# A change to a kernel

A Trainium2 kernel in Tile. Each change is traced through the code before it is run; then its result is given, and at the end why.

## The inputs

From the reference program:

~~~python
kernel_name = 'mk_macaron_d1_jaxref_r8_c379bd'
def setup_inputs(seed: int=0):
    np.random.seed(seed)
    _w = jnp.asarray
    def _L0_attn_setup():
        import jax, jax.numpy as jnp
        import numpy as np
        import math
        DIM = 128
        NUM_HEADS = 16
        HEAD_DIM = DIM // NUM_HEADS
        MAX_BIAS = 8.0
        SCALE = HEAD_DIM ** (-0.5)
        def _alibi_slopes(n):
            def pow2(n):
                start = 2.0 ** (-2.0 ** (-(math.log2(n) - 3)))
                return [start * start ** i for i in range(n)]
            if math.log2(n).is_integer():
                return pow2(n)
            c = 2 ** math.floor(math.log2(n))
            return pow2(c) + _alibi_slopes(2 * c)[0::2][:n - c]
        def _rotate_half(t):
            t1, t2 = jnp.split(t, 2, axis=-1)
            return jnp.concatenate([-t2, t1], axis=-1)
        key = jax.random.key(seed)
        k1, k2, k3, k4 = jax.random.split(key, 4)
        B, N, C = (2, 256, DIM)
        x = jax.random.normal(k1, (B, N, C), dtype=jnp.float32)
        qkv_w = jax.random.normal(k2, (3 * C, C), dtype=jnp.float32) * C ** (-0.5)
        proj_w = jax.random.normal(k3, (C, C), dtype=jnp.float32) * C ** (-0.5)
        proj_b = jax.random.normal(k4, (C,), dtype=jnp.float32) * 0.01
        slopes = jnp.asarray(np.array(_alibi_slopes(NUM_HEADS), dtype=np.float32))
        return {'x': x, 'qkv_w': qkv_w, 'proj_w': proj_w, 'proj_b': proj_b, 'slopes': slopes}
    _L0_attn_in = _L0_attn_setup()
    def _L0_ffn_setup():
        import jax, jax.numpy as jnp
        import numpy as np
        D = 128
        F = 352
        E = 8
        TOP_K = 2
        key = jax.random.key(seed)
        ks = jax.random.split(key, 6)
        std = 0.02
        x = jax.random.normal(ks[0], (2, 256, D), dtype=jnp.float32)
        router_w = jax.random.normal(ks[1], (D, E), dtype=jnp.float32) * std
        w1 = jax.random.normal(ks[2], (E, D, F), dtype=jnp.float32) * std
        v1 = jax.random.normal(ks[3], (E, D, F), dtype=jnp.float32) * std
        w2 = jax.random.normal(ks[4], (E, F, D), dtype=jnp.float32) * std
        bias = jnp.zeros((D,), dtype=jnp.float32)
        return {'x': x, 'router_w': router_w, 'w1': w1, 'v1': v1, 'w2': w2, 'bias': bias}
    _L0_ffn_in = _L0_ffn_setup()
    _d = {'L0_attn_x': _L0_attn_in['x'], 'L0_attn_qkv_w': _L0_attn_in['qkv_w'], 'L0_attn_proj_w': _L0_attn_in['proj_w'], 'L0_attn_proj_b': _L0_attn_in['proj_b'], 'L0_attn_slopes': _L0_attn_in['slopes'], 'L0_ffn_router_w': _L0_ffn_in['router_w'], 'L0_ffn_w1': _L0_ffn_in['w1'], 'L0_ffn_v1': _L0_ffn_in['v1'], 'L0_ffn_w2': _L0_ffn_in['w2'], 'L0_ffn_bias': _L0_ffn_in['bias']}
    _x0 = _d['L0_attn_x']
    _d['L0_attn_x'] = jax.random.normal(jax.random.fold_in(jax.random.key(seed), 1), (8, 256, 128), dtype=_x0.dtype)
    del _x0
    return _d
~~~

## The kernel

This version passes the check below.

~~~python
from contextlib import ExitStack
import concourse.bass as bass
import concourse.tile as tile
from concourse import mybir
from concourse.masks import make_identity
from concourse._compat import with_exitstack
F32 = mybir.dt.float32
I32 = mybir.dt.int32
AF = mybir.ActivationFunctionType
ALU = mybir.AluOpType
AX = mybir.AxisListType
P = 128
D = 128
E = 8
F = 352
FC = [(0, 128), (128, 128), (256, 96)]
NB, SEQ = 8, 256
NBLK = 4
TT = 4
TB = TT * P
H, HD = 16, 8
LN_EPS = 1e-5
LAG = 2
@with_exitstack
def tile_macaron(
    ctx: ExitStack,
    tc: tile.TileContext,
    x: bass.AP,
    qkv_wT: bass.AP,
    proj_wT: bass.AP,
    proj_b: bass.AP,
    slopes: bass.AP,
    router_w: bass.AP,
    w1: bass.AP,
    v1: bass.AP,
    w2: bass.AP,
    bias: bass.AP,
    rope: bass.AP,
    out: bass.AP,
):
    nc = tc.nc
    xf = x.rearrange("b (n p) d -> p (b n) d", p=P)
    of = out.rearrange("b (n p) d -> p (b n) d", p=P)
    const = ctx.enter_context(tc.tile_pool(name="const", bufs=1))
    res = ctx.enter_context(tc.tile_pool(name="res", bufs=1))
    work = ctx.enter_context(tc.tile_pool(name="work", bufs=2))
    PS = bass.MemoryType.PSUM
    ps_a = ctx.enter_context(tc.tile_pool(name="ps_a", bufs=4, space=PS))
    ps_b = ctx.enter_context(tc.tile_pool(name="ps_b", bufs=2, space=PS))
    ps_c = ctx.enter_context(tc.tile_pool(name="ps_c", bufs=2, space=PS))
    xs0 = []
    for b in range(NBLK):
        t = res.tile([P, TT, D], F32, tag=f"x0_{b}", name=f"x0_{b}")
        nc.sync.dma_start(t, xf[:, b * TT : (b + 1) * TT, :])
        xs0.append(t)
    rw = const.tile([P, E], F32, name="rw")
    nc.scalar.dma_start(rw, router_w)
    w1s = const.tile([P, E, F], F32, name="w1s")
    v1s = const.tile([P, E, F], F32, name="v1s")
    w2s = const.tile([P, E, len(FC), D], F32, name="w2s")
    hb = const.tile([P, D], F32, name="hb")
    pb = const.tile([P, D], F32, name="pb")
    sl = const.tile([P, H], F32, name="sl")
    for e in range(E):
        nc.sync.dma_start(w1s[:, e, :], w1[e])
        nc.scalar.dma_start(v1s[:, e, :], v1[e])
        nc.sync.dma_start(
            w2s[:, e, 0:2, :], w2[e, 0:256, :].rearrange("(c p) d -> p c d", p=P)
        )
        nc.scalar.dma_start(w2s[:96, e, 2, :], w2[e, 256:F, :])
        if e == 0:
            nc.scalar.dma_start(hb, bias.partition_broadcast(P))
    qkvT = const.tile([P, 3 * D], F32, name="qkvT")
    nc.sync.dma_start(qkvT, qkv_wT)
    pwT = const.tile([P, D], F32, name="pwT")
    nc.sync.dma_start(pwT, proj_wT)
    cs = const.tile([P, 2, 2, 2, HD], F32, name="cs")
    nc.sync.dma_start(cs, rope.rearrange("(n p) a b d -> p n a b d", p=P))
    nc.sync.dma_start(pb, proj_b.partition_broadcast(P))
    nc.sync.dma_start(sl, slopes.partition_broadcast(P))
    ident = const.tile([P, P], F32, name="ident")
    make_identity(nc, ident)
    eps = const.tile([P, 1], F32, name="eps")
    nc.vector.memset(eps, LN_EPS)
    tri = const.tile([P, E, E], F32, name="tri")
    nc.gpsimd.memset(tri, 1.0)
    nc.gpsimd.affine_select(
        out=tri, in_=tri, compare_op=ALU.is_gt, fill=0.0, base=0,
        pattern=[[1, E], [-1, E]], channel_multiplier=0,
    )
    qkpad = []
    for i in range(2):
        t = const.tile([P, 2, H, 32], F32, tag=f"qkp{i}", name=f"qkp{i}")
        nc.gpsimd.memset(t, 0.0)
        qkpad.append(t)
    alibi = const.tile([P, H, 2, SEQ], F32, name="alibi")
    def build_alibi():
        di = work.tile([P, 2, SEQ], I32, tag="di", name="di", bufs=1)
        nc.gpsimd.iota(di, pattern=[[-P, 2], [1, SEQ]], base=0, channel_multiplier=-1)
        df = work.tile([P, 2, SEQ], F32, tag="df", name="df", bufs=1)
        nc.vector.tensor_copy(df, di)
        nc.vector.tensor_scalar(df, df, 0.0, None, ALU.min)
        for h in range(H):
            nc.gpsimd.tensor_scalar(
                alibi[:, h, :, :], df, sl[:, h : h + 1], 8.0, ALU.mult, ALU.mult
            )
            yield
    def run(*gens):
        for g in gens:
            for _ in g:
                pass
    def ln_stats(xt, tag):
        st = work.tile([P, TT, 6], F32, tag="st", name=f"st_{tag}")
        mv = work.tile([P, TT, 2], F32, tag="mv", name=f"mv_{tag}", bufs=4)
        for t in range(TT):
            nc.vector.bn_stats(st[:, t, :], xt[:, t, :])
            nc.vector.bn_aggr(mv[:, t, :], st[:, t, :])
        rs = work.tile([P, TT], F32, tag="rs", name=f"rs_{tag}", bufs=4)
        nc.scalar.activation(rs, mv[:, :, 1], AF.Sqrt, bias=eps)
        return mv, rs
    def ln_apply(xt, stats, xn, xnT, tag):
        mv, rs = stats
        nc.vector.reciprocal(rs, rs)
        for t in range(TT):
            nc.vector.tensor_scalar(
                xn[:, t, :], xt[:, t, :], mv[:, t, 0:1], rs[:, t : t + 1],
                ALU.subtract, ALU.mult,
            )
        yield
        pt = ps_b.tile([P, TB], F32, tag="B", name=f"lnT_{tag}")
        for t in range(TT):
            nc.tensor.transpose(pt[:, t * P : (t + 1) * P], xn[:, t, :], ident)
        yield
        nc.scalar.copy(xnT, pt)
        yield
    def route(xnT, wt, tag):
        pl = ps_c.tile([P, TT, E], F32, tag="C", name=f"rl_{tag}")
        for t in range(TT):
            nc.tensor.matmul(pl[:, t, :], xnT[:, t * P : (t + 1) * P], rw, start=True, stop=True)
        yield
        mx = work.tile([P, TT], F32, tag="r_mx", name=f"r_mx_{tag}")
        sc = work.tile([P, TT, E], F32, tag="r_sc", name=f"r_sc_{tag}")
        sm = work.tile([P, TT], F32, tag="r_sm", name=f"r_sm_{tag}")
        full = [P, TT, E]
        nc.vector.tensor_reduce(mx, pl, AX.X, ALU.max)
        nc.vector.tensor_tensor(sc, pl, mx.unsqueeze(2).to_broadcast(full), ALU.subtract)
        nc.scalar.activation(sc, sc, AF.Exp)
        yield
        nc.vector.tensor_reduce(sm, sc, AX.X, ALU.add)
        nc.vector.reciprocal(sm, sm)
        nc.vector.tensor_tensor(sc, sc, sm.unsqueeze(2).to_broadcast(full), ALU.mult)
        yield
        quad = [P, TT, E, E]
        other = sc.unsqueeze(2).to_broadcast(quad)
        own = sc.unsqueeze(3).to_broadcast(quad)
        gt = work.tile(quad, F32, tag="r_gt", name=f"r_gt_{tag}")
        eq = work.tile(quad, F32, tag="r_eq", name=f"r_eq_{tag}")
        nc.vector.tensor_tensor(gt, other, own, ALU.is_gt)
        nc.vector.tensor_tensor(eq, other, own, ALU.is_equal)
        nc.vector.tensor_tensor(eq, eq, tri.unsqueeze(1).to_broadcast(quad), ALU.mult)
        yield
        nc.vector.tensor_tensor(gt, gt, eq, ALU.add)
        rank = work.tile(full, F32, tag="r_rank", name=f"r_rank_{tag}")
        nc.vector.tensor_reduce(rank, gt, AX.X, ALU.add)
        nc.vector.scalar_tensor_tensor(wt, rank, 1.5, sc, ALU.is_lt, ALU.mult)
        yield
    def ffn_in(i, b):
        return dict(
            xn=res.tile([P, TT, D], F32, tag=f"xn_{b}", name=f"xn{i}_{b}"),
            xnT=res.tile([P, TB], F32, tag=f"xnT_{b}", name=f"xnT{i}_{b}"),
            wt=res.tile([P, TT, E], F32, tag=f"wt_{b}", name=f"wt{i}_{b}"),
            xb=res.tile([P, TT, D], F32, tag=f"xb_{b}", name=f"xb{i}_{b}"),
        )
    def ffn_prep(i, b, xt, stats, io):
        nc.gpsimd.tensor_tensor(
            io["xb"], xt, hb.unsqueeze(1).to_broadcast([P, TT, D]), ALU.add
        )
        yield from ln_apply(xt, stats, io["xn"], io["xnT"], f"f{i}_{b}")
        yield from route(io["xnT"], io["wt"], f"f{i}_{b}")
    def scaled(i, b, e, io):
        xw = work.tile([P, TT, D], F32, tag="xw", name=f"xw{i}_{b}_{e}")
        nc.gpsimd.tensor_tensor(
            xw, io["xn"], io["wt"][:, :, e].unsqueeze(2).to_broadcast([P, TT, D]), ALU.mult
        )
        yield
        pt = ps_b.tile([P, TB], F32, tag="B", name=f"xwT{i}_{b}_{e}")
        for t in range(TT):
            nc.tensor.transpose(pt[:, t * P : (t + 1) * P], xw[:, t, :], ident)
        xwT = work.tile([P, TB], F32, tag="xwT", name=f"xwTs{i}_{b}_{e}")
        nc.scalar.copy(xwT, pt)
        yield xwT
    def ffn(i, ios, post, side):
        units = [(b, e) for b in range(NBLK) for e in range(E)]
        ahead = {}
        def start(n):
            if n < len(units):
                b, e = units[n]
                ahead[n] = scaled(i, b, e, ios[b])
                next(ahead[n])
        pend, posts, yts = [], [], {}
        def second():
            b, e, c, ht = pend.pop(0)
            n = FC[c][1]
            nc.tensor.matmul(
                yts[b], w2s[:n, e, c, :], ht[:n, :],
                start=(e == 0 and c == 0), stop=(e == E - 1 and c == len(FC) - 1),
            )
            if e == E - 1 and c == len(FC) - 1:
                posts.append(post(b, yts.pop(b)))
        start(0)
        xwT = next(ahead.pop(0))
        start(1)
        for n, (b, e) in enumerate(units):
            io = ios[b]
            nxt = None
            if e == 0:
                yts[b] = ps_c.tile([P, TB], F32, tag="C", name=f"yT{i}_{b}")
            for c, (f0, fn) in enumerate(FC):
                pg = ps_a.tile([P, TB], F32, tag="A", name=f"g{i}_{b}_{e}_{c}")
                pv = ps_a.tile([P, TB], F32, tag="A", name=f"v{i}_{b}_{e}_{c}")
                nc.tensor.matmul(
                    pg[:fn, :], w1s[:, e, f0 : f0 + fn], io["xnT"], start=True, stop=True
                )
                nc.tensor.matmul(
                    pv[:fn, :], v1s[:, e, f0 : f0 + fn], xwT, start=True, stop=True
                )
                gs = work.tile([P, TB], F32, tag="mid", name=f"gs{i}_{b}_{e}_{c}", bufs=4)
                nc.scalar.activation(gs[:fn, :], pg[:fn, :], AF.Gelu)
                ht = work.tile([P, TB], F32, tag="wide", name=f"ht{i}_{b}_{e}_{c}", bufs=9)
                nc.vector.tensor_tensor(ht[:fn, :], gs[:fn, :], pv[:fn, :], ALU.mult)
                pend.append((b, e, c, ht))
                if c == 1 and n + 1 < len(units):
                    nxt = next(ahead.pop(n + 1))
                if len(pend) > LAG:
                    second()
                for g in list(posts):
                    if next(g, "end") == "end":
                        posts.remove(g)
                side()
            start(n + 2)
            xwT = nxt
        while pend:
            second()
        run(*posts)
    def ffn_sum(i, b, yT, xb, to):
        ys = work.tile([P, TB], F32, tag="ys", name=f"ys{i}_{b}")
        nc.scalar.activation(ys, yT, AF.Copy, scale=0.5)
        yield
        pt = ps_b.tile([P, TT, D], F32, tag="B", name=f"yt{i}_{b}")
        for t in range(TT):
            nc.tensor.transpose(pt[:, t, :], ys[:, t * P : (t + 1) * P], ident)
        yield
        nc.vector.tensor_tensor(to, pt, xb, ALU.add)
        yield
    ios = [ffn_in(0, b) for b in range(NBLK)]
    nc.vector.tensor_scalar(hb, hb, 0.5, None, ALU.mult)
    stats = [ln_stats(xs0[b], f"f0_{b}") for b in range(NBLK)]
    for b in range(NBLK):
        run(ffn_prep(0, b, xs0[b], stats[b], ios[b]))
    x1b, an = {}, {}
    def post1(b, yT):
        x1 = work.tile([P, TT, D], F32, tag="x1", name=f"x1_{b}")
        yield from ffn_sum(0, b, yT, ios[b]["xb"], x1)
        x1b[b] = res.tile([P, TT, D], F32, tag=f"xb_{b}", name=f"x1b_{b}")
        an[b] = res.tile([P, TB], F32, tag=f"xnT_{b}", name=f"anT_{b}")
        nc.gpsimd.tensor_tensor(
            x1b[b], x1, pb.unsqueeze(1).to_broadcast([P, TT, D]), ALU.add
        )
        st = ln_stats(x1, f"a_{b}")
        yield
        xn = work.tile([P, TT, D], F32, tag="an", name=f"an_{b}")
        yield from ln_apply(x1, st, xn, an[b], f"a_{b}")
    seqs = {}
    def att_prep(s):
        blk, off = s // 2, (s % 2) * SEQ
        qT = work.tile([P, 4, SEQ], F32, tag="qT", name=f"qT_{s}")
        kT = work.tile([P, 4, SEQ], F32, tag="kT", name=f"kT_{s}")
        vs = work.tile([P, 2, D], F32, tag="vs", name=f"vs_{s}", bufs=3)
        seqs[s] = (qT, kT, vs)
        pads = []
        for t in range(2):
            pq = ps_c.tile([P, 3 * D], F32, tag="C", name=f"qkv_{s}_{t}")
            nc.tensor.matmul(
                pq, an[blk][:, off + t * P : off + (t + 1) * P], qkvT, start=True, stop=True
            )
            yield
            nc.scalar.copy(vs[:, t, :], pq[:, 2 * D :])
            qk = pq[:, : 2 * D].rearrange("p (a h d) -> p a h d", a=2, d=HD)
            t1 = work.tile([P, 2, H, HD], F32, tag="t1", name=f"t1_{s}_{t}")
            t2 = work.tile([P, 2, H, HD], F32, tag="t2", name=f"t2_{s}_{t}")
            def tab(i, d0, d1):
                return cs[:, t, i, :, d0:d1].unsqueeze(2).to_broadcast([P, 2, H, d1 - d0])
            h2 = HD // 2
            nc.vector.tensor_tensor(t1, qk, tab(0, 0, HD), ALU.mult)
            nc.vector.tensor_tensor(t2[:, :, :, 0:h2], qk[:, :, :, h2:HD], tab(1, 0, h2), ALU.mult)
            nc.vector.tensor_tensor(t2[:, :, :, h2:HD], qk[:, :, :, 0:h2], tab(1, h2, HD), ALU.mult)
            pad = qkpad[t]
            nc.gpsimd.tensor_tensor(pad[:, :, :, 0:HD], t1, t2, ALU.add)
            pads.append(pad)
            yield
        for a, dst in ((0, qT), (1, kT)):
            for g2 in range(2):
                pt = ps_b.tile([P, 2, SEQ], F32, tag="B", name=f"qkT_{s}_{a}_{g2}")
                for gi in range(2):
                    g = g2 * 2 + gi
                    for t in range(2):
                        nc.tensor.transpose(
                            pt[:, gi, t * P : (t + 1) * P],
                            pads[t][:, a, g * 4 : (g + 1) * 4, :].rearrange("p h d -> p (h d)"),
                            ident,
                        )
                if g2 == 0:
                    nc.scalar.copy(dst[:, 0:2, :], pt)
                else:
                    nc.vector.tensor_copy(dst[:, 2:4, :], pt)
                yield
    def scores(s, g, st):
        qT, kT, _ = seqs[s]
        ps = [
            ps_a.tile([P, 2, SEQ], F32, tag="A", name=f"s_{s}_{g}_{j}") for j in range(4)
        ]
        for qb in range(2):
            for j in range(4):
                r = slice(32 * j, 32 * j + HD)
                nc.tensor.matmul(
                    ps[j][:, qb, :], qT[r, g, qb * P : (qb + 1) * P], kT[r, g, :],
                    start=True, stop=True,
                )
        es = []
        for j in range(4):
            h = 4 * g + j
            neg = work.tile([P, 2, SEQ], F32, tag="mid", name=f"neg_{s}_{h}", bufs=4)
            ex = work.tile([P, 2, SEQ], F32, tag="wide", name=f"ex_{s}_{h}", bufs=9)
            for qb in range(2):
                nc.vector.tensor_tensor_reduce(
                    out=neg[:, qb, :], in0=ps[j][:, qb, :], in1=alibi[:, h, qb, :],
                    scale=-1.0, scalar=3.0e38, op0=ALU.add, op1=ALU.min,
                    accum_out=st["least"][:, qb, h : h + 1],
                )
                nc.scalar.activation(
                    ex[:, qb, :], neg[:, qb, :], AF.Exp,
                    bias=st["least"][:, qb, h : h + 1], scale=-1.0,
                    accum_out=st["sum"][:, qb, h : h + 1],
                )
            es.append(ex)
        return es
    def values(s, g, es, st):
        _, _, vs = seqs[s]
        if g == 0:
            st["o"] = ps_c.tile([P, 2, D], F32, tag="C", name=f"o_{s}")
        ets = []
        def tr(j):
            pt = ps_b.tile([P, 2, SEQ], F32, tag="B", name=f"eT_{s}_{g}_{j}")
            for kc in range(2):
                for qb in range(2):
                    nc.tensor.transpose(
                        pt[:, kc, qb * P : (qb + 1) * P],
                        es[j][:, qb, kc * P : (kc + 1) * P], ident,
                    )
            et = work.tile([P, 2, SEQ], F32, tag="et", name=f"et_{s}_{g}_{j}", bufs=3)
            if j == 3:
                nc.scalar.copy(et, pt)
            else:
                nc.vector.tensor_copy(et, pt)
            ets.append(et)
        def av(j):
            h = 4 * g + j
            c = slice(h * HD, (h + 1) * HD)
            for qb in range(2):
                for kc in range(2):
                    nc.tensor.matmul(
                        st["o"][:, qb, c], ets[j][:, kc, qb * P : (qb + 1) * P], vs[:, kc, c],
                        start=(kc == 0), stop=(kc == 1),
                    )
        tr(0)
        for j in range(1, 4):
            tr(j)
            av(j - 1)
        av(3)
    x2 = {}
    def att_post(s, st):
        blk, t0 = s // 2, (s % 2) * 2
        if t0 == 0:
            x2[blk] = res.tile([P, TT, D], F32, tag=f"x0_{blk}", name=f"x2_{blk}")
        rs = work.tile([P, 2, H], F32, tag="ars", name=f"ars_{s}")
        nc.vector.reciprocal(rs, st["sum"])
        o = work.tile([P, 2, D], F32, tag="o", name=f"os_{s}")
        for qb in range(2):
            nc.vector.tensor_tensor(
                o[:, qb, :].rearrange("p (h d) -> p h d", d=HD),
                st["o"][:, qb, :].rearrange("p (h d) -> p h d", d=HD),
                rs[:, qb, :].unsqueeze(2).to_broadcast([P, H, HD]), ALU.mult,
            )
        yield
        pt = ps_b.tile([P, SEQ], F32, tag="B", name=f"oT_{s}")
        for qb in range(2):
            nc.tensor.transpose(pt[:, qb * P : (qb + 1) * P], o[:, qb, :], ident)
        oT = work.tile([P, SEQ], F32, tag="oT", name=f"oTs_{s}")
        nc.scalar.copy(oT, pt)
        yield
        pp = ps_c.tile([P, 2, D], F32, tag="C", name=f"pr_{s}")
        for qb in range(2):
            nc.tensor.matmul(
                pp[:, qb, :], oT[:, qb * P : (qb + 1) * P], pwT, start=True, stop=True
            )
        nc.vector.tensor_tensor(
            x2[blk][:, t0 : t0 + 2, :], pp, x1b[blk][:, t0 : t0 + 2, :], ALU.add
        )
        yield
    ios2 = []
    def block_post(b):
        st = ln_stats(x2[b], f"f1_{b}")
        ios2.append(ffn_in(1, b))
        yield
        yield from ffn_prep(1, b, x2[b], st, ios2[b])
    alibi_gen = build_alibi()
    ffn(0, ios, post1, lambda: next(alibi_gen, None))
    run(alibi_gen)
    run(att_prep(0))
    side = []
    def advance(n):
        for _ in range(n):
            while side and next(side[0], "end") == "end":
                side.pop(0)
            if not side:
                return
    steps = [(s, g) for s in range(NB) for g in range(4)]
    pend, st = None, {}
    for s, g in steps:
        if g == 0:
            st[s] = dict(
                least=work.tile([P, 2, H], F32, tag="least", name=f"least_{s}"),
                sum=work.tile([P, 2, H], F32, tag="sum", name=f"sum_{s}"),
            )
            if s + 1 < NB:
                nxt = att_prep(s + 1)
                side.insert(0, nxt)
        es = scores(s, g, st[s])
        if pend is not None:
            ps_, pg_, pes = pend
            values(ps_, pg_, pes, st[ps_])
            if pg_ == 3:
                side.append(att_post(ps_, st[ps_]))
                if ps_ % 2 == 1:
                    side.append(block_post(ps_ // 2))
        pend = (s, g, es)
        advance(4)
        if g == 3 and s + 1 < NB:
            run(nxt)
    ps_, pg_, pes = pend
    values(ps_, pg_, pes, st[ps_])
    side.append(att_post(ps_, st[ps_]))
    side.append(block_post(ps_ // 2))
    run(*side)
    def post2(b, yT):
        y = work.tile([P, TT, D], F32, tag="y", name=f"y_{b}")
        yield from ffn_sum(1, b, yT, ios2[b]["xb"], y)
        nc.sync.dma_start(of[:, b * TT : (b + 1) * TT, :], y)
    ffn(1, ios2, post2, lambda: None)
def _rope():
    import numpy as np
    inv = (1.0 / 10000.0 ** (np.arange(0, HD, 2, dtype=np.float32) / np.float32(HD))).astype(np.float32)
    fr = (np.arange(SEQ, dtype=np.float32)[:, None] * inv[None, :]).astype(np.float64)
    sin, cos = np.sin(fr), np.cos(fr)
    cos = np.concatenate([cos, cos], axis=1)
    sin = np.concatenate([-sin, sin], axis=1)
    scale = HD ** -0.5
    table = np.stack(
        [np.stack([cos * scale, cos], axis=1), np.stack([sin * scale, sin], axis=1)], axis=1
    )
    return np.ascontiguousarray(table.astype(np.float32))
def kernel(**inputs):
    import numpy as np
    import concourse.bacc as bacc
    from concourse.bass_utils import run_bass_kernel_spmd
    nc = bacc.Bacc("TRN2", target_bir_lowering=False, num_devices=1)
    given = {k: np.asarray(v) for k, v in inputs.items()}
    laid = {
        "x": given["L0_attn_x"],
        "qkv_wT": given["L0_attn_qkv_w"].T,
        "proj_wT": given["L0_attn_proj_w"].T,
        "proj_b": given["L0_attn_proj_b"],
        "slopes": given["L0_attn_slopes"],
        "router_w": given["L0_ffn_router_w"],
        "w1": given["L0_ffn_w1"],
        "v1": given["L0_ffn_v1"],
        "w2": given["L0_ffn_w2"],
        "bias": given["L0_ffn_bias"],
        "rope": _rope(),
    }
    arrays, args = {}, []
    for name, a in laid.items():
        a = np.ascontiguousarray(a)
        arrays[f"in_{name}_dram"] = a
        args.append(
            nc.dram_tensor(
                f"in_{name}_dram", a.shape, mybir.dt.from_np(a.dtype), kind="ExternalInput"
            ).ap()
        )
    args.append(nc.dram_tensor("out_0_dram", (NB, SEQ, D), F32, kind="ExternalOutput").ap())
    with tile.TileContext(nc) as tc:
        tile_macaron(tc, *args)
    r = run_bass_kernel_spmd(nc, [arrays], core_ids=[0])
    return r.results[0]["out_0_dram"]
~~~

## The check

Each version is built for the chip and then run in the instruction-level simulator with its race detector on. The run must end, and the outputs must be finite and agree with the reference within bounds. A version can fail by a data race, a semaphore race, a deadlock, NaN or inf, wrong values, a read of memory that it has not written, or a refusal by the build. The simulator fills memory that was never written with NaN and refuses most reads of bytes that still belong to an earlier tile. Tile gives a tile its slot at its first write; tiles of one tag take their slots in the order in which the code first writes them, while other ready work may be reordered; a deadlock over slots is found when the kernel is built.

## Change 1, to the kernel above

~~~diff
--- before.py
+++ after.py
@@ -93,6 +93,12 @@
         t = const.tile([P, 2, H, 32], F32, tag=f"qkp{i}", name=f"qkp{i}")
         nc.gpsimd.memset(t, 0.0)
         qkpad.append(t)
+    vpad = []
+    for i in range(2):
+        t = const.tile([P, 2, H, 32], F32, tag=f"vp{i}", name=f"vp{i}")
+        nc.gpsimd.memset(t, 0.0)
+        nc.gpsimd.memset(t[:, :, :, HD : HD + 1], 1.0)
+        vpad.append(t)
     alibi = const.tile([P, H, 2, SEQ], F32, name="alibi")
     def build_alibi():
         di = work.tile([P, 2, SEQ], I32, tag="di", name="di", bufs=1)
@@ -255,8 +261,11 @@
     ios = [ffn_in(0, b) for b in range(NBLK)]
     nc.vector.tensor_scalar(hb, hb, 0.5, None, ALU.mult)
     stats = [ln_stats(xs0[b], f"f0_{b}") for b in range(NBLK)]
-    for b in range(NBLK):
-        run(ffn_prep(0, b, xs0[b], stats[b], ios[b]))
+    run(ffn_prep(0, 0, xs0[0], stats[0], ios[0]))
+    def beside():
+        for b in range(1, NBLK):
+            yield from ffn_prep(0, b, xs0[b], stats[b], ios[b])
+        yield from build_alibi()
     x1b, an = {}, {}
     def post1(b, yT):
         x1 = work.tile([P, TT, D], F32, tag="x1", name=f"x1_{b}")
@@ -275,7 +284,7 @@
         blk, off = s // 2, (s % 2) * SEQ
         qT = work.tile([P, 4, SEQ], F32, tag="qT", name=f"qT_{s}")
         kT = work.tile([P, 4, SEQ], F32, tag="kT", name=f"kT_{s}")
-        vs = work.tile([P, 2, D], F32, tag="vs", name=f"vs_{s}", bufs=3)
+        vs = vpad[s % 2]
         seqs[s] = (qT, kT, vs)
         pads = []
         for t in range(2):
@@ -284,7 +293,9 @@
                 pq, an[blk][:, off + t * P : off + (t + 1) * P], qkvT, start=True, stop=True
             )
             yield
-            nc.scalar.copy(vs[:, t, :], pq[:, 2 * D :])
+            nc.scalar.copy(
+                vs[:, t, :, 0:HD], pq[:, 2 * D :].rearrange("p (h d) -> p h d", d=HD)
+            )
             qk = pq[:, : 2 * D].rearrange("p (a h d) -> p a h d", a=2, d=HD)
             t1 = work.tile([P, 2, H, HD], F32, tag="t1", name=f"t1_{s}_{t}")
             t2 = work.tile([P, 2, H, HD], F32, tag="t2", name=f"t2_{s}_{t}")
@@ -340,14 +351,12 @@
                 nc.scalar.activation(
                     ex[:, qb, :], neg[:, qb, :], AF.Exp,
                     bias=st["least"][:, qb, h : h + 1], scale=-1.0,
-                    accum_out=st["sum"][:, qb, h : h + 1],
                 )
             es.append(ex)
         return es
     def values(s, g, es, st):
         _, _, vs = seqs[s]
-        if g == 0:
-            st["o"] = ps_c.tile([P, 2, D], F32, tag="C", name=f"o_{s}")
+        po = ps_c.tile([P, SEQ], F32, tag="C", name=f"o_{s}_{g}")
         ets = []
         def tr(j):
             pt = ps_b.tile([P, 2, SEQ], F32, tag="B", name=f"eT_{s}_{g}_{j}")
@@ -365,33 +374,41 @@
             ets.append(et)
         def av(j):
             h = 4 * g + j
-            c = slice(h * HD, (h + 1) * HD)
-            for qb in range(2):
-                for kc in range(2):
-                    nc.tensor.matmul(
-                        st["o"][:, qb, c], ets[j][:, kc, qb * P : (qb + 1) * P], vs[:, kc, c],
-                        start=(kc == 0), stop=(kc == 1),
-                    )
+            for kc in range(2):
+                nc.tensor.matmul(
+                    po[32 * j : 32 * (j + 1), :], vs[:, kc, h, :], ets[j][:, kc, :],
+                    start=(kc == 0), stop=(kc == 1),
+                )
         tr(0)
         for j in range(1, 4):
             tr(j)
             av(j - 1)
         av(3)
+        oT = work.tile([P, SEQ], F32, tag="og", name=f"og_{s}_{g}")
+        nc.scalar.copy(oT, po)
+        return oT
+    def normalize(s, g, oT, st):
+        if g == 0:
+            st["o"] = work.tile([P, 2, D], F32, tag="o", name=f"os_{s}")
+        pt = ps_b.tile([P, 2, 4, 32], F32, tag="B", name=f"ogT_{s}_{g}")
+        for qb in range(2):
+            nc.tensor.transpose(
+                pt[:, qb, :, :].rearrange("p j d -> p (j d)"), oT[:, qb * P : (qb + 1) * P], ident
+            )
+        rs = work.tile([P, 2, 4], F32, tag="ars", name=f"ars_{s}_{g}")
+        nc.vector.reciprocal(rs, pt[:, :, :, HD])
+        w = 4 * HD
+        nc.vector.tensor_tensor(
+            st["o"][:, :, g * w : (g + 1) * w].rearrange("p q (j d) -> p q j d", d=HD),
+            pt[:, :, :, 0:HD], rs.unsqueeze(3).to_broadcast([P, 2, 4, HD]), ALU.mult,
+        )
+        yield
     x2 = {}
     def att_post(s, st):
         blk, t0 = s // 2, (s % 2) * 2
         if t0 == 0:
             x2[blk] = res.tile([P, TT, D], F32, tag=f"x0_{blk}", name=f"x2_{blk}")
-        rs = work.tile([P, 2, H], F32, tag="ars", name=f"ars_{s}")
-        nc.vector.reciprocal(rs, st["sum"])
-        o = work.tile([P, 2, D], F32, tag="o", name=f"os_{s}")
-        for qb in range(2):
-            nc.vector.tensor_tensor(
-                o[:, qb, :].rearrange("p (h d) -> p h d", d=HD),
-                st["o"][:, qb, :].rearrange("p (h d) -> p h d", d=HD),
-                rs[:, qb, :].unsqueeze(2).to_broadcast([P, H, HD]), ALU.mult,
-            )
-        yield
+        o = st["o"]
         pt = ps_b.tile([P, SEQ], F32, tag="B", name=f"oT_{s}")
         for qb in range(2):
             nc.tensor.transpose(pt[:, qb * P : (qb + 1) * P], o[:, qb, :], ident)
@@ -413,9 +430,9 @@
         ios2.append(ffn_in(1, b))
         yield
         yield from ffn_prep(1, b, x2[b], st, ios2[b])
-    alibi_gen = build_alibi()
-    ffn(0, ios, post1, lambda: next(alibi_gen, None))
-    run(alibi_gen)
+    first = beside()
+    ffn(0, ios, post1, lambda: next(first, None))
+    run(first)
     run(att_prep(0))
     side = []
     def advance(n):
@@ -430,7 +447,6 @@
         if g == 0:
             st[s] = dict(
                 least=work.tile([P, 2, H], F32, tag="least", name=f"least_{s}"),
-                sum=work.tile([P, 2, H], F32, tag="sum", name=f"sum_{s}"),
             )
             if s + 1 < NB:
                 nxt = att_prep(s + 1)
@@ -438,7 +454,8 @@
         es = scores(s, g, st[s])
         if pend is not None:
             ps_, pg_, pes = pend
-            values(ps_, pg_, pes, st[ps_])
+            oT = values(ps_, pg_, pes, st[ps_])
+            side.append(normalize(ps_, pg_, oT, st[ps_]))
             if pg_ == 3:
                 side.append(att_post(ps_, st[ps_]))
                 if ps_ % 2 == 1:
@@ -448,12 +465,13 @@
         if g == 3 and s + 1 < NB:
             run(nxt)
     ps_, pg_, pes = pend
-    values(ps_, pg_, pes, st[ps_])
+    oT = values(ps_, pg_, pes, st[ps_])
+    side.append(normalize(ps_, pg_, oT, st[ps_]))
     side.append(att_post(ps_, st[ps_]))
     side.append(block_post(ps_ // 2))
     run(*side)
     def post2(b, yT):
-        y = work.tile([P, TT, D], F32, tag="y", name=f"y_{b}")
+        y = work.tile([P, TT, D], F32, tag="x1", name=f"y_{b}")
         yield from ffn_sum(1, b, yT, ios2[b]["xb"], y)
         nc.sync.dma_start(of[:, b * TT : (b + 1) * TT, :], y)
     ffn(1, ios2, post2, lambda: None)
~~~

### Trace

1. The hunks in order:
- `vpad`: two const tiles [P,2,16,32], zeroed, with column 8 set to 1.
- `beside()`: prep of blocks 1..3, then `build_alibi`, as the side generator of `ffn(0)`.
- `vs = vpad[s % 2]` replaces the three-slot tag `vs`; its copy goes to `[:, t, :, 0:HD]`.
- The Exp loses `accum_out`; the `sum` tile goes.
- `values`: one `po` per (s,g) in tag C (2 slots). The matmuls write partitions 32j..32j+31, and the result is copied to new tag `og` (default `bufs=2`).
- `normalize`: a generator with a tile of tag B (2 slots), `ars`, and `st["o"]` now in SBUF.
- `att_post` loses its first stage. `normalize` is appended to `side` at each step.
- `y` moves to tag `x1`.

2. Space, bytes per partition.
- Before, const: 80000 with 32-byte padding (w1s 11264, v1s 11264, w2s 12288, alibi 32768, qkp 8192, the rest 4224).
- Before, res: 33280. Before, work: 95040 (wide 18432, mid 8192, qT and kT 16384, et 6144, and so on). Total 208320.
- Change: +8192 vpad, −3072 vs, +2048 og, −192 ars, −256 sum, −4096 y = +2624, giving 210944.
- The Trainium skill's SBUF page gives about 208 KiB usable, 212992. It fits by about 1,900.

3. Does `ffn(0)` read `xn` or `wt` of a block before `beside` writes it? `ffn_prep` has 3+5 = 8 yields. `side()` runs 3 times a unit, so blocks 1, 2 and 3 are written after 8, 16 and 24 calls. Unit 8 is the first of block 1, and `start(n + 2)` reaches it at the end of n=6, after 21 calls. Unit 16 is reached at n=14, unit 24 at n=22. The alibi needs 16 more calls of the 96. In tag C, `rl` tiles share with `yT0` alone, since `yT1` is first written after call 24. Closed.

4. Are the `vpad` values right? `vs[:, kc, h, :]` holds 8 values, a 1 and 23 zeros, all written by memset or copy. With `ets[j][:, kc, :]` as moving operand, `po[32j+d, q]` is the unnormalised output, and row 32j+8 is the sum of exponentials. Output starts at 0/32/64/96 are the column tile positions allowed by the Trainium skill's TensorE page. Each `start=(kc == 0)` clears only its own quadrant, so the four groups do not disturb one another. All 128 rows are written before `nc.scalar.copy(oT, po)`.

5. Is the two-way reuse of `vpad` safe? `att_prep(s+1)` first runs in `advance(4)` of step (s,0), after `values(s-1,3)` has been traced. The overwrite is therefore a tracked write after read. Closed.

6. Shapes in `normalize`: after the transpose `pt[q, qb, j, d]`; `pt[:, :, :, HD]` is [P,2,4]; the product is [P,2,4,8] into 32 columns at 32g. Only one input of each VectorE instruction is PSUM. Legal. `att_post` always follows the four `normalize` of its sequence in `side`, so `o` is complete.

7. Can tag `og` with two slots keep up? `og(k+2)` needs the slot of `og(k)`, freed by `normalize(k)` (n_k, with k = 4s+g). `values(k)` is traced at step k+1, where n_k joins the tail of `side`. Each step takes 4 yields. Per pair of sequences the demand is 2×(8 `att_prep` + 4 `normalize` + 2 `att_post`) + 9 `block_post` = 37 against 32 yields, where the old demand was 2×(8+3)+9 = 31. The lag has to be run by hand.

8. First trips. Step 0: prep(1) has 4 yields left. Step 1: n0 joins; prep(1) is used up. Step 2: n0, n1 run. Step 3: n2. Step 4: prep(2) at the front; n3, post(0) join. Step 5: n4 joins; prep(2) is used up. Step 6: n5 joins; n3, post, post, n4 run. `og(5)`, traced before n3, needs n3; n3 can still be scheduled earlier, because the B tiles ahead of it need only `po(5)`, which has a slot. Step 7: n5, n6. No cycle here.

9. Middle trips.
- Step 8: prep(3) at the front; n7, post(1), block_post(0) join; prep runs 4.
- Step 9: n8 joins; prep(3) is used up.
- Step 10: n9 joins; n7, two of post(1), one of block_post run.
- Step 11: `values(10)` writes `po(10)`, and its copy to `og(10)` waits for n8, because `og(8)` and `og(9)` hold both slots. The four yields go to block_post: xn, transposes, copy, `rl` matmul. `side` is now block_post (4 left), n8, n9, n10.
- Step 12 is (3,0): `side.insert(0, nxt)` puts prep(4) ahead of them. `values(11)` writes `po(11)`, and its copy to `og(11)` also waits on n8 and n9. The four yields go to prep(4), which traces `qkv_4_0` and `qkv_4_1` in tag C.
- Step 13: `values(12)`, then prep(4)'s `qkT` tiles in tag B.
- Step 14: `values(13)`; the last 4 of block_post. Only step 15 traces n8, after `values(14)`.

10. Does that late trace make a cycle, or may n8 be moved forward? Tag C order is `po(10)`, `rl`, `po(11)`, `qkv_4_0`, .... The `rl` tile can be read and freed, after which `po(11)` takes its slot. Both C slots are then held by `po(10)` and `po(11)`, which are released only by copies into `og(10)` and `og(11)`. Those need an `og` slot, hence n8 (or n9, traced later still). n8 first writes its tile `ogT_2_0` in tag B. Tiles of a tag are first written in code order, so this comes after the `qkT_4` tiles. Their transposes read `pads`, written from `qkv_4_0` and `qkv_4_1`, which need a C slot. That is `qkv_4_0` → `po(10)` → `og(10)` → n8 → B order → `qkT_4` → `qkv_4_0`: a closed cycle.

11. Could another release break it? n8's own input `og(8)` is ready and its PE work is otherwise free; only the order in tag B holds it. Tag C has no third slot and `og` has only two. No reordering of ready work helps, since each edge is a data dependency, a slot wait or an in-tag order.

12. Remaining place: `y` in tag `x1`. Its former users finish in `ffn(0)`, so it closes.

13. Weighing: values, operands and space hold. The slot cycle over `og`, C and B at steps 11 to 15 is certain on every schedule and is met while the kernel is built. The forecast is a deadlock.

Verdict before the run: it deadlocks (chance of passing: 4 in 100).

### Result

The version deadlocked.

~~~text
DeadlockException: Deadlock detected!
Tile og_2_2_2800 (needed by I-2801, InstTensorCopy from kernel.py::388) is waiting for a slot of tag 'og' of pool 'work' (bufs=2); all of that tag's slots are held by og_2_0_2595, og_2_1_2694.
Tile qkv_4_0_2897 (needed by I-2898, InstMatmult from kernel.py::292) is waiting for a slot of tag 'C' of pool 'ps_c' (bufs=2); all of that tag's slots are held by o_2_2_2763, o_2_3_2856.
Tile et_3_0_3_2982 (needed by I-2983, InstTensorCopy from kernel.py::371) is waiting for a slot of tag 'et' of pool 'work' (bufs=3); all of that tag's slots are held by et_3_0_0_2957, et_3_0_1_2964, et_3_0_2_2973.
Tile ex_3_13_3126 (needed by I-3128, InstActivation from kernel.py::351) is waiting for a slot of tag 'wide' of pool 'work' (bufs=9); all of that tag's slots are held by ex_3_10_3039, ex_3_11_3045, ex_3_12_3120, ex_3_4_2928, ex_3_5_2934, ex_3_6_2940, ex_3_7_2946, ex_3_8_3027, ex_3_9_3033.
Tile xw1_0_2_4961 (needed by I-4962, InstTensorTensor from kernel.py::188) is waiting for a slot of tag 'xw' of pool 'work' (bufs=2); all of that tag's slots are held by xw1_0_0_4917, xw1_0_1_4926.
If the tiles on a line above must be live at the same time, raise bufs= for their tag or give some of them another tag.
  line 519, in kernel: with tile.TileContext(nc) as tc:
~~~

## Trying a fix

Step 10 found this cycle: og_2_2 waits while og_2_0 and og_2_1 hold `og`, and qkv_4_0 waits behind o_2_2 and o_2_3. The repair must trace each `normalize` before later `og` copies, outside the four-yield budget; two spare slots alone would only tolerate that queue's lag.

~~~diff
--- before.py
+++ after.py
@@ -456,5 +456,5 @@
             ps_, pg_, pes = pend
             oT = values(ps_, pg_, pes, st[ps_])
-            side.append(normalize(ps_, pg_, oT, st[ps_]))
+            run(normalize(ps_, pg_, oT, st[ps_]))
             if pg_ == 3:
                 side.append(att_post(ps_, st[ps_]))
~~~

Every `og` tile in the loop now has its reader traced before the next `values`, so `po` can leave tag C. `side` demands 29 of 32 yields per pair; `att_post(s)` is traced before step 4s+9 first writes the `o` tile two sequences later. Space stays 210944. The last `normalize` may stay queued, since no `values` follows. Remaining risk lies in the untested 32-row matmul outputs and in a second slot wait that the deadlock hid. Chance of passing: 89 in 100.

The patched version passed the check.

The pass confirms that running `normalize` at once in the loop cures the `og` deadlock; the patched version was not run on a chip. The cause's "outside the four-yield budget" is stricter than the cycle needs: the front of `side` would also trace the reader before the next `values`. The clause on two spare slots is too kind to them: four `og` slots would not hold the lag. The copy to og_5_0, traced in step 21, would need the `normalize` of (4,0), which `side` traces only in step 26. By then o_5_0 and o_5_1 hold tag C, qkv_7_0 stands behind them, and the `qkT_7` tiles stand ahead of ogT_4_0 in tag B, so the same cycle closes. The patch gives up interleaving `normalize` with the queued stages. No run tested the other hunks alone, and no other place shows the slip.

## Why change 1 failed

The deciding rule comes from the check's text: a tile takes its slot at its first write, and tiles of one tag are first written in code order. A reader traced late cannot be moved ahead of its own tag's queue. Before the change no `og` stage stood between `values` and its C slot: one `o` tile served a whole sequence, and `side` owed 31 yields against 32.

On a chip. The build stops while the instructions are being ordered, so no program exists and nothing reaches a chip.

The trace in hindsight. The forecast was right. Steps 9 and 10 decided it and hold, and the message prints the holders they name. Recounted: 8 yields in `att_prep`, 1 in `normalize`, 2 in `att_post` and 9 in `block_post` give 37 against 32, and 31 before the change. The `normalize` of (2,0) is traced in step 15. The space sum of 210944 bytes also recounts.

Steps 3, 4, 5, 6 and 12 are not settled by the deadlock itself. The patched version keeps `beside`, `vpad`, the 32-row outputs and `y` in tag `x1`, so its pass supports them in the simulator.

To carry over. When the only reader of a pooled tile is moved into a queued generator, count the yields demanded against those supplied, and check whether its own first write falls, in its tag's code order, behind tiles that need the slots it must free.
